# Four-layer image network with normalised convolutions, tanh mixing, attention and spectral convolution

A Trainium2 kernel in raw Bass, and a series of changes to it. Each change is traced through the code, then its result is given.

Each engine runs its own program, and semaphores alone order them. Many on-chip tiles are views of one buffer, `arena`, so tiles of different layers share columns. In layer 1 `pe` issues `spread` matmuls into PSUM and `act` applies `tanh`. Products by `dve` and the pool engine then fill an eight-slot `ring`, which `mix` on `pe` reads, and `sum_out` writes `lo`, which `sp` stores to `l1_dram`. `sp` loads the inputs of the later layers, `xd` and `ld`, with `tail_in`, and some layer-1 semaphores carry starting credits (`START`, `MIX_CREDIT` and others) so that the first waits pass.

## The inputs

The reference program's inputs, by name, type and shape:

~~~text
x: float32 [8, 32, 128, 128]
L0_conv_conv_w: float32 [32, 32, 3, 3]
L0_conv_conv_b: float32 [32]
L0_conv_bn_gamma: float32 [32]
L0_conv_bn_beta: float32 [32]
L0_conv_filt_x: float32 [1, 1, 3, 3]
L0_conv_filt_y: float32 [1, 1, 3, 3]
L1_conv_weight: float32 [32, 32, 3, 3]
L1_conv_bias: float32 [32]
L1_conv_op_w: float32 [81, 9]
L1_conv_op_b: float32 [81]
L2_conv_gate_w: float32 [1]
L2_conv_gate_b: float32 [1]
L3_conv_w1r: float32 [32, 32, 16, 16]
L3_conv_w1i: float32 [32, 32, 16, 16]
L3_conv_w2r: float32 [32, 32, 16, 16]
L3_conv_w2i: float32 [32, 32, 16, 16]
L3_conv_conv_w: float32 [32, 32, 3, 3]
L3_conv_conv_b: float32 [32]
~~~

## The kernel

This version passes the check below. Parts that the changes do not touch are left out, as marked.

~~~python
from contextlib import ExitStack
import concourse.bass as bass
from concourse import mybir
F32 = mybir.dt.float32
BF16 = mybir.dt.bfloat16
ALU = mybir.AluOpType
ACT = mybir.ActivationFunctionType
AX = mybir.AxisListType
B, C, H, W = 8, 32, 128, 128
P = 128
G = P // C
RB = H // G
PW = W + 2
PLANE = (H + 2) * PW
TAIL = 8
CR = 4
CHUNKS = RB // CR
SPAN = CR * PW
NPX = CR * W
TAPS = 9
STACKS = 3
COMBOS = 21
ITEMS = 2 * COMBOS
MODES = 16
KX = 2 * MODES
BIAS_ROWS = 3
PAIRS = [(0, 0), (1, 0), (2, 0), (0, 1), (1, 1), (0, 2)]
KROWS = BIAS_ROWS + TAPS * len(PAIRS)
ROWS2 = 64
GN_EPS = BN_EPS = 1e-5
MAG_EPS = 1e-6
SPREADS = 3
TRING = 8
START = 1
EVAC_CREDIT = 1
TANH_CREDIT = 2
DVE_CREDIT = 2
MIX_CREDIT = TRING // 2 - 1
SLOTS = CHUNKS * COMBOS
BATCH_ITEMS = 2 * SLOTS
LEAD = 3
QC = C // 4
XROWS = RB + 2
XSPAN = XROWS * PW
HALVES = 2
YPW = W + 4
POOL_ITEMS = BATCH_ITEMS // 3
DVE_ITEMS = BATCH_ITEMS - POOL_ITEMS
CONST = {}
# ... lines 50 to 54 left out
NCONST = _at
def pool_item(n):
    return n % SPREADS == 1
def pool_before(n):
    return (n + 1) // SPREADS
def dve_before(n):
    return n - pool_before(n)
def tap_pair(s, q):
    if s < 18:
        return (4 * (s // 9) + q, s % 9)
    k = 4 * (s - 18) + q
    return (8, k) if k < TAPS else None
def stack_of(s):
    return s // 9 if s < 18 else 2
class Ticks:
    def __init__(self, eng, sem):
        self.eng, self.sem, self.n = eng, sem, 0
    def inc(self, ins):
        ins.then_inc(self.sem, 1)
        self.n += 1
        return ins
    def wait(self):
        self.eng.wait_ge(self.sem, self.n)
def after(eng, sem, n):
    if n > 0:
        eng.wait_ge(sem, n)
def four_layers(nc, x, conv0_w, conv0_b, bn_gamma, bn_beta, filt_x, filt_y, conv1_w, mix1_w, conv1_b, op_rows,
                gate_w, gate_b, w1r, w1i, w2r, w2i, conv3_w, conv3_b, consts, out):
    def dram(name, shape, dt=F32):
        return nc.dram_tensor(name, shape, dt, kind="Internal")
    PADDED = C * PLANE + TAIL
# ... lines 86 to 95 left out
    def image_rows(t, b):
        return t.ap()[b:b + 1, 0:C * PLANE].rearrange("a (c h w) -> (a h) c w", c=C, w=PW)
    def image(t, b):
        return t[b].rearrange("c h w -> h c w")
    def window(t, b, first, n):
        planes = bass.AP(tensor=t, offset=b * PADDED, ap=[[PLANE, C], [RB * PW, G], [1, (RB - CR + 2) * PW + 2 + SPAN]])
        return planes[:, :, first:first + n]
    with ExitStack() as ctx:
        def sb(name, shape, dt=F32):
            return ctx.enter_context(nc.sbuf_tensor(name, shape, dt))
        def once(name):
            return ctx.enter_context(nc.semaphore(name))
        counted = []
        def sem(name):
            counted.append(once(name))
            return counted[-1]
        def two(name, make=once):
            return [make(name + "0"), make(name + "1")]
# ... lines 114 to 140 left out
        bn_m = sb("bn_m", [P, 2 * C])
        gam = sb("gam", [P, 2 * C])
        fil = sb("fil", [P, 2 * TAPS])
        f3 = sb("f3", [P, 9])
        f5 = sb("f5", [P, 5, 5])
        gate = sb("gate", [P, 2])
        gate_h = sb("gate_h", [P, 2])
        r2 = sb("r2", [P, W])
        rn = sb("rn", [P, W])
        ra = sb("ra", [P, W])
        rp = sb("rp", [P, 3, PW], BF16)
        gray = sb("gray", [P, W + 4])
        dog = sb("dog", [P, W + 2])
        cs = sb("cs", [P, 3, 2, 4, MODES, B])
        ps = ctx.enter_context(nc.psum_tensor("ps", [P, 8, NPX], F32))
        def part(at, n, rows=P):
            return arena[0:rows, at:at + n]
        def planes(at, width=W):
            return part(at, C * width).rearrange("p (c w) -> p c w", c=C)
        raw = [part(12288, 4096), part(16384, 4096)]
        xpad = [part(20480 + XSPAN * n, XSPAN).rearrange("p (r w) -> p r w", w=PW) for n in range(2)]
        ylo = part(29320, 2 * G * NPX).rearrange("p (a g n) -> p a g n", a=2, g=G)
        op_in = part(33416, COMBOS * P, KROWS)
        op_rest = part(36104, COMBOS * P, KROWS)
        shift = part(38792, 5 * P).rearrange("p (a n) -> p a n", a=5)
        bst = part(39432, B * CHUNKS * 6).rearrange("p (n s) -> p n s", s=6)
        halo = part(39816, 4 * W).rearrange("p (a e w) -> p a e w", a=2, e=2)
        xt = [planes(0), planes(4096)]
        yt = [planes(8192), planes(12288)]
        yp = [planes(16384, YPW), planes(30928, YPW)]
        xn1 = [planes(20608, PW), planes(35152, PW)]
        sqr = planes(24768)
        sq = part(28864, 2 * NPX).rearrange("p (a n) -> p a n", a=2)
        stack = part(16384, 2 * STACKS * G * SPAN).rearrange("p (a s g n) -> p a s g n", a=2, s=STACKS, g=G)
        ring = part(8192, TRING * 2 * NPX).rearrange("p (a n) -> p a n", a=TRING)
        lo = part(39312, 2 * NPX).rearrange("p (a n) -> p a n", a=2)
        xd = [planes(0), planes(8192)]
        ld = [planes(4096), planes(12288)]
        xn3 = [planes(16384, PW), planes(20544, PW)]
        cpad = [part(24704 + XSPAN * n, XSPAN).rearrange("p (r w) -> p r w", w=PW) for n in range(2)]
        lo3 = part(33544, 2 * G * NPX).rearrange("p (a g n) -> p a g n", a=2, g=G)
        z = part(37640, C * 2 * KX).rearrange("p (c r x) -> p c r x", c=C, r=2)
        wm = part(0, 4 * C * 64).rearrange("p (r t o m) -> p r t o m", r=2, t=2, o=C)
        ys = part(37640, 2048).rearrange("p (a b m) -> p a b m", a=8, b=B)
        v2 = part(0, C * B * 2 * MODES, KX).rearrange("p (o b m) -> p o b m", o=C, b=B)
        v2b = part(22592, C * 2 * MODES, KX).rearrange("p (o m) -> p o m", o=C)
        u = part(20544, 2048).rearrange("p (m n) -> p m n", m=C // 2)
        xe = [planes(8192), planes(24704)]
        le = [planes(12288), planes(16384)]
        def const(name, rows=P):
            a, b = CONST[name]
            return k[0:rows, a:b]
        dogm = const("dog").rearrange("p (a n) -> p a n", a=5)
        sobm = const("sobel").rearrange("p (a n) -> p a n", a=5)
        dftw = const("dft_w").rearrange("p (r n) -> p r n", r=2)
        idftw = const("idft_w")
        class Norm:
            def __init__(self, name):
                self.stats, self.mean, self.dev, self.var, self.shifted, self.root, self.ready, self.out = (
                    once(f"{name}_{s}") for s in ("stats", "mean", "dev", "var", "shifted", "root", "ready", "out"))
        gn0, gn1, gn2, gn3 = Norm("gn0"), Norm("gn1"), Norm("gn2"), Norm("gn3")
        const_loaded, shift_loaded, bias0_loaded, par_loaded, zero_ready, init_done, op_ready, op_copied, w0_loaded, w3_loaded = (once(n) for n in (
            "const_loaded", "shift_loaded", "bias0_loaded", "par_loaded", "zero_ready", "init_done", "op_ready", "op_copied", "w0_loaded", "w3_loaded"))
        border_done = once("border_done")
        step0, step1, step3 = once("step0"), once("step1"), once("step3")
        conv0_mm, conv0_evac, conv0_stat = (once(n) for n in ("conv0_mm", "conv0_evac", "conv0_stat"))
        x_loaded, y_stored = two("x_loaded"), two("y_stored")
        bn_dev, bn_mat, bn_var, bn_sd, bn_ready = (once(n) for n in ("bn_dev", "bn_mat", "bn_var", "bn_sd", "bn_ready"))
        xt_loaded, yt_loaded, x1_stored, xn1_stored, parts_stored, rows_stored = (two(n) for n in (
            "xt_loaded", "yt_loaded", "x1_stored", "xn1_stored", "parts_stored", "rows_stored"))
        relu_main, relu_done, c5_mm, c3_mm, c3_sq, c5_used, c3_used = (once(n) for n in (
            "relu_main", "relu_done", "c5_mm", "c3_mm", "c3_sq", "c5_used", "c3_used"))
        norm_sq, norm_sum, norm_root, norm_part, norm_split = (once(n) for n in ("norm_sq", "norm_sum", "norm_root", "norm_part", "norm_split"))
        stack_loaded, norms_loaded, l1_stored = (two(n, sem) for n in ("stack_loaded", "norms_loaded", "l1_stored"))
        spread_mm, tanh_done, prod_dve, prod_pool, mix_mm, sum_evac = (sem(n) for n in (
            "spread_mm", "tanh_done", "prod_dve", "prod_pool", "mix_mm", "sum_evac"))
        xd_loaded, ld_loaded, x3_stored, xn3_stored, cpad_loaded, l3_stored = (two(n) for n in (
            "xd_loaded", "ld_loaded", "x3_stored", "xn3_stored", "cpad_loaded", "l3_stored"))
        x2_done, gray_mm, gray_done, dog_mm, dog_copy, sob_mm, sob_sq, mag_sum, mag_root, att_tanh, gain_done, att_mul, x3_done = (once(n) for n in (
            "x2_done", "gray_mm", "gray_done", "dog_mm", "dog_copy", "sob_mm", "sob_sq", "mag_sum", "mag_root", "att_tanh", "gain_done", "att_mul", "x3_done"))
        wrap_ready, dfth_mm, dfth_copy, dftw_mm, dftw_copy, conv3_mm, conv3_evac = (once(n) for n in (
            "wrap_ready", "dfth_mm", "dfth_copy", "dftw_mm", "dftw_copy", "conv3_mm", "conv3_evac"))
        wm_loaded, spec_mm, spec_copy, spec_stored, spec_loaded = (once(n) for n in ("wm_loaded", "spec_mm", "spec_copy", "spec_stored", "spec_loaded"))
        xe_loaded, le_loaded, out_stored = two("xe_loaded", sem), two("le_loaded", sem), two("out_stored", sem)
        slice_done, idfth_mm, idfth_copy, idftw_mm, out_mul, out_done = (sem(n) for n in (
            "slice_done", "idfth_mm", "idfth_copy", "idftw_mm", "out_mul", "out_done"))
        def settle(eng):
            eng.nop(nofuse=True)
        block = ctx.enter_context(nc.Block())
        PARS = 11
        BORDERS = (2 * (2 + 1) + 3) * B
        HALF = CHUNKS // 2
        LOAD_STACK = 16 * 4 * STACKS
        SUM = 2 * SPREADS
        @block.sync
        def _(sp):
            def rows_in(tile, src, loaded):
                for h0 in (0, H // 2):
                    sp.dma_start(tile[h0:h0 + H // 2, :, :], src[h0:h0 + H // 2]).then_inc(loaded, 16)
            def x_in(b):
                own = x[b].rearrange("c (g r) w -> g c (r w)", g=G)
                rows = x[b].rearrange("c (g r) w -> g c r w", g=G)
                for g in range(G):
                    sp.dma_start(raw[b % 2][C * g:C * g + C, :], own[g]).then_inc(x_loaded[b % 2], 16)
                for g in range(1, G):
                    sp.dma_start(halo[C * g:C * g + C, b % 2, 0, :], rows[g - 1, :, RB - 1, :]).then_inc(x_loaded[b % 2], 16)
                    sp.dma_start(halo[C * g - C:C * g, b % 2, 1, :], rows[g, :, 0, :]).then_inc(x_loaded[b % 2], 16)
# ... lines 248 to 298 left out
            def stack_in(b, chunk):
                par = chunk % 2
                for j in range(4 * STACKS):
                    s, q = divmod(j, 4)
                    dy, dx = divmod(min(j, 8), 3)
                    sp.dma_start(stack[C * q:C * q + C, par, s, :, :],
                                 window(pad1, b, (chunk * CR + dy) * PW + dx, SPAN)).then_inc(stack_loaded[par], 16)
            def norms_in(b, chunk):
                par = chunk % 2
                rows = rows_dram.ap()[b].rearrange("k (i e n) -> k e i n", i=G // 2, e=2)
                for e in range(2):
                    sp.dma_start(norms[ROWS2 * e + BIAS_ROWS:ROWS2 * e + KROWS, par, :, :],
                                 rows[:, e, :, chunk * SPAN:chunk * SPAN + SPAN]).then_inc(norms_loaded[par], 16)
            for h in range(B + 1):
# ... lines 313 to 315 left out
                if h == B:
                    sp.wait_ge(c3_mm, 8 * (B - 1))
                    sp.wait_ge(xn1_stored[0], 16 * (B // 2))
                    sp.wait_ge(border_done, 16 * BORDERS)
                    sp.wait_ge(rows_stored[0], 16 * 18 * (B // 2))
                    norms_in(0, 0)
                    stack_in(0, 0)
                if h == 0:
                    continue
                par = (h - 1) % 2
                sp.wait_ge(gn1.stats, h)
                sp.dma_start(x1_dram[h - 1], xt[par]).then_inc(x1_stored[par], 16)
                sp.wait_ge(gn1.out, 4 * h)
                sp.dma_start(image_rows(pad1, h - 1)[1:H + 1], xn1[par]).then_inc(xn1_stored[par], 16)
                if h + 1 < B:
                    sp.wait_ge(x1_stored[par], 16 * ((h - 1) // 2 + 1))
                    rows_in(xt[par], image(x, h + 1), xt_loaded[par])
                shifted_norms(h - 1)
            for par in range(2):
                sp.wait_ge(xn1_stored[par], 16 * (B // 2))
                sp.wait_ge(x1_stored[par], 16 * (B // 2))
            def tail_in(t):
                sp.dma_start(xd[t % 2], x1_dram[t]).then_inc(xd_loaded[t % 2], 16)
                rows_in(ld[t % 2], image(l1_dram, t), ld_loaded[t % 2])
            for n in range(B * CHUNKS):
                if n + 1 < B * CHUNKS:
                    if n:
                        sp.wait_ge(mix_mm, START + MIX_CREDIT + n * COMBOS)
                    if n + 1 == CHUNKS:
                        sp.wait_ge(rows_stored[1], 16 * 18 * (B // 2))
                    norms_in((n + 1) // CHUNKS, (n + 1) % CHUNKS)
                    stack_in((n + 1) // CHUNKS, (n + 1) % CHUNKS)
                if n:
                    b, chunk = divmod(n - 1, CHUNKS)
                    sp.wait_ge(sum_evac, START + EVAC_CREDIT + n)
                    rows = l1_dram[b].rearrange("c (g r) w -> g c (r w)", g=G)[:, :, chunk * NPX:chunk * NPX + NPX]
                    sp.dma_start(rows, lo[:, (n - 1) % 2, :]).then_inc(l1_stored[(n - 1) % 2], 16)
                if n == CHUNKS + 4:
                    for par in range(2):
                        sp.wait_ge(l1_stored[par], START + 16 * HALF)
                    tail_in(0)
            sp.wait_ge(sum_evac, START + EVAC_CREDIT + B * CHUNKS)
            rows = l1_dram[B - 1].rearrange("c (g r) w -> g c (r w)", g=G)[:, :, RB * W - NPX:RB * W]
            sp.dma_start(rows, lo[:, 1, :]).then_inc(l1_stored[1], 16)
            for par in range(2):
                sp.wait_ge(l1_stored[par], START + 16 * HALF * B)
            sp.wait_ge(mix_mm, START + MIX_CREDIT + B * SLOTS)
            tail_in(1)
            def bands_out(t):
                bands = l3_dram[t].rearrange("c (g e j r) w -> e j c g (r w)", g=G, e=HALVES, j=4)
                for half in range(HALVES):
                    sp.wait_ge(conv3_evac, 2 * t + half + 1)
                    for j in range(4):
                        sp.dma_start(bands[half, j], lo3[C * j:C * j + C, half, :, :]).then_inc(l3_stored[half], 16)
            for t in range(B):
                par = t % 2
                if t >= 2:
                    bands_out(t - 2)
                sp.wait_ge(x3_done, 4 * (t + 1))
                sp.dma_start(x3_dram[t], xd[par]).then_inc(x3_stored[par], 16)
                sp.wait_ge(gn3.out, 4 * (t + 1))
                sp.wait_ge(wrap_ready, t + 1)
                rows = image_rows(pad3, t)
                sp.dma_start(rows[1:H + 1], xn3[par]).then_inc(xn3_stored[par], 16)
                sp.dma_start(rows[0:1], xn3[par][H - 1:H, :, :]).then_inc(xn3_stored[par], 16)
                sp.dma_start(rows[H + 1:H + 2], xn3[par][0:1, :, :]).then_inc(xn3_stored[par], 16)
                if t + 2 < B:
                    sp.wait_ge(x3_stored[par], 16 * (t // 2 + 1))
                    tail_in(t + 2)
                sp.wait_ge(xn3_stored[par], 48 * (t // 2 + 1))
                after(sp, conv3_mm, 2 * (t - 1))
                bands = bass.AP(tensor=pad3, offset=t * PADDED, ap=[[PLANE, C], [RB * PW, G], [1, XSPAN]])
                for g in range(G):
                    sp.dma_start(cpad[par][C * g:C * g + C, :, :].rearrange("p r w -> p (r w)"), bands[:, g, :]).then_inc(cpad_loaded[par], 16)
            sp.wait_ge(x3_stored[0], 16 * (B // 2))
            sp.wait_ge(gn3.out, 4 * (B - 1))
            for r, t, w in ((0, 0, w1r), (1, 0, w1i), (0, 1, w2r), (1, 1, w2i)):
                for q in range(4):
                    sp.dma_start(wm[C * q:C * q + C, r, t, :, :],
                                 w[:, :, 4 * q:4 * q + 4, :].rearrange("i o x y -> i o (x y)")).then_inc(wm_loaded, 16)
            for t in (B - 2, B - 1):
                bands_out(t)
# ... lines 398 to 422 left out
        def _(pe):
            def group_means(gn, n):
                pe.wait_ge(gn.stats, n + 1)
                after(pe, gn.shifted, n)
                for half, e in enumerate((1, 4)):
                    m = pe.matmul(ps[:, 4, 0:C], const("mean"), st[:, :, e], start=half == 0, stop=half == 1)
                m.then_inc(gn.mean, 1)
            def group_vars(gn, n):
                pe.wait_ge(gn.dev, n + 1)
                for half in range(2):
                    m = pe.matmul(ps[:, 4, 0:C], const("var"), dev[:, :, half], start=half == 0, stop=half == 1)
                m.then_inc(gn.var, 1)
# ... lines 435 to 446 left out
            def image_means(b):
                pe.wait_ge(gn0.stats, b + 1)
                after(pe, conv0_evac, 2 * (b - 1))
                pe.matmul(ps[:, 4, 0:1], const("same_o"), agg0[:, 0:1], start=True, stop=True).then_inc(gn0.mean, 1)
                pe.wait_ge(gn0.dev, b + 1)
                pe.matmul(ps[:, 5, 0:1], const("same_o"), col0[:, 2:3], start=True, stop=True).then_inc(gn0.var, 1)
            def conv0(b, half):
                pe.wait_ge(gn0.out, b + 1)
                after(pe, conv0_evac, 2 * b + half - 1)
                conv(w_conv0, xpad[b % 2], half, 4 * half).then_inc(conv0_mm, 1)
            image_means(0)
# ... lines 458 to 468 left out
            def filter5(h, n):
                pe.wait_ge(relu_done, 4 * h + n // 2 + 1)
                after(pe, c5_used, 8 * h + n - 1)
                for d in range(5):
                    m = pe.matmul(ps[:, n % 2, :], circ[:, d, :], yp[h % 2][:, 4 * n:4 * n + 4, 4 - d:4 - d + W], start=d == 0, stop=d == 4)
                m.then_inc(c5_mm, 1)
            def filter3(h, n):
                after(pe, c3_sq, 8 * h + n - 1)
                for d in range(3):
                    m = pe.matmul(ps[:, 2 + n % 2, :], circ[:, 5 + d, :], yp[h % 2][:, 4 * n:4 * n + 4, 4 - d:4 - d + W], start=d == 0, stop=d == 2)
                m.then_inc(c3_mm, 1)
# ... lines 480 to 493 left out
            def spread(b, n):
                chunk, s, half = n // ITEMS, n % ITEMS // 2, n % 2
                par, bank = chunk % 2, 2 * (n % SPREADS)
                if n % ITEMS == 0:
                    pe.wait_ge(norms_loaded[par], START + 32 * (b * HALF + chunk // 2 + 1))
                if pool_item(n):
                    pe.wait_ge(tanh_done, START + TANH_CREDIT + b * BATCH_ITEMS + n - SPREADS + 1)
# ... lines 501 to 508 left out
            def mix(b, c):
                chunk, s = divmod(c, COMBOS)
                par = chunk % 2
                if s == 0:
                    pe.wait_ge(stack_loaded[par], START + LOAD_STACK * (b * HALF + chunk // 2 + 1))
                    pe.wait_ge(sum_evac, START + b * CHUNKS + chunk)
                    for n in range(STACKS):
                        for g in range(G):
# ... lines 517 to 520 left out
                for g in range(G):
                    m = pe.matmul(ps[C * g:C * g + C, SUM + par, :], w_mix[:, s, :],
                                  ring[:, (2 * c + g // 2) % TRING, NPX * (g % 2):NPX * (g % 2) + NPX], start=False, stop=s == COMBOS - 1)
                m.then_inc(mix_mm, 1)
            def layer1(b, last=False):
                for c in range(SLOTS):
                    for n in (2 * (c + LEAD), 2 * (c + LEAD) + 1):
                        if n < BATCH_ITEMS:
                            spread(b, n)
                        elif not last:
                            spread(b + 1, n - BATCH_ITEMS)
                    mix(b, c)
# ... lines 533 to 537 left out
            def blur(t):
                pe.wait_ge(gray_done, t + 1)
                for d in range(5):
                    m = pe.matmul(ps[:, 5, W:2 * W], dogm[:, d, :], gray[:, d:d + W], start=d == 0, stop=d == 4)
                m.then_inc(dog_mm, 1)
            def sobel(t):
                pe.wait_ge(dog_copy, t + 1)
                for n, d in enumerate((0, 2)):
                    m = pe.matmul(ps[:, 5, 2 * W:3 * W], sobm[:, n, :], dog[:, d:d + W], start=n == 0, stop=n == 1)
                for d in range(3):
                    m = pe.matmul(ps[:, 5, 3 * W:4 * W], sobm[:, 2 + d, :], dog[:, d:d + W], start=d == 0, stop=d == 2)
                m.then_inc(sob_mm, 1)
            def dft_rows(t, n):
                pe.wait_ge(gn3.out, 4 * t + n + 1)
                after(pe, dfth_copy, 4 * t + n - 1)
                for c in range(QC * n, QC * n + QC):
                    at = 2 * KX * (c % QC)
                    m = pe.matmul(ps[:, 6 + n % 2, at:at + 2 * KX], xn3[t % 2][:, c, 1:W + 1], const("dft_h"), start=True, stop=True)
                m.then_inc(dfth_mm, 1)
            def dft_columns(t):
                pe.wait_ge(dfth_copy, 4 * (t + 1))
                after(pe, dftw_copy, 3 * t)
                for half in range(2):
                    for xx in range(4):
# ... lines 562 to 567 left out
            def gray_sum(t, n):
                pe.wait_ge(gn2.out, 4 * t + n + 1)
                if n == 0:
                    after(pe, att_tanh, t)
                for c in range(QC * n, QC * n + QC):
                    m = pe.matmul(ps[:, 5, 0:W], ident[:, :], xn3[t % 2][:, c, 1:W + 1], start=c == 0, stop=c == C - 1)
                if n == 3:
                    m.then_inc(gray_mm, 1)
            def conv3(t, half):
                if half == 0:
                    pe.wait_ge(cpad_loaded[t % 2], 64 * (t // 2 + 1))
                after(pe, conv3_evac, 2 * t + half)
                conv(w_conv3, cpad[t % 2], half, 0).then_inc(conv3_mm, 1)
            pe.wait_ge(w3_loaded, 16 * 3 * G)
            pe.wait_ge(shift_loaded, 32)
            pe.wait_ge(sum_evac, START + EVAC_CREDIT + B * CHUNKS)
            for t in range(B + 2):
                if t >= 2:
                    conv3(t - 2, 0)
                if t < B:
                    group_means(gn2, t)
                    group_vars(gn2, t)
                for n in range(4):
                    if 1 <= t <= B:
                        dft_rows(t - 1, n)
                    if t < B and n:
                        gray_sum(t, n - 1)
                if t < B:
                    gray_sum(t, 3)
                if 1 <= t <= B:
                    dft_columns(t - 1)
                if t < B:
                    blur(t)
                    sobel(t)
                if t >= 2:
                    conv3(t - 2, 1)
                if t < B:
                    after(pe, dftw_copy, 3 * t)
                    group_means(gn3, t)
                    group_vars(gn3, t)
            pe.wait_ge(wm_loaded, 16 * 16)
            pe.wait_ge(dftw_copy, 3 * B)
            pe.wait_ge(conv3_evac, 2 * B)
            for turn in range(4):
                for m_ in range(KX):
                    for q in range(4):
                        grp = (turn + q) % 4
                        x8, ky = 2 * grp + m_ // MODES, m_ % MODES
                        t, xx = divmod(x8, 4)
                        for r in range(2):
                            m = pe.matmul(ps[C * q:C * q + C, grp, 16 * m_:16 * m_ + 16], wm[C * q:C * q + C, r, t, :, xx * MODES + ky],
                                          cs[C * q:C * q + C, 1 - r:3 - r, t, xx, ky, :], start=r == 0, stop=r == 1)
            m.then_inc(spec_mm, 1)
            with pe.Fori(0, B) as b:
                pe.wait_ge(slice_done, START + b + 1)
                for half in range(2):
                    if half == 0:
                        pe.wait_ge(idfth_copy, START + 2 * b)
                    settle(pe)
                    for j in range(8 * half, 8 * half + 8):
                        for q in range(4):
                            c, s = 2 * j + q // 2, q % 2
                            m = pe.matmul(ps[C * q:C * q + C, j // 4, H * (j % 4):H * (j % 4) + H], v2b[:, c, :],
                                          const("idft_h", KX)[:, H * s:H * s + H], start=True, stop=True)
                    m.then_inc(idfth_mm, 1)
                for half in range(2):
                    pe.wait_ge(idfth_copy, START + 2 * b + half + 1)
                    if half == 0:
                        pe.wait_ge(out_mul, START + 8 * b)
                    else:
                        pe.wait_ge(out_mul, START + 8 * b + 4)
                    for c in range(16 * half, 16 * half + 16):
# ... lines 640 to 643 left out
        def _(act):
# ... lines 645 to 649 left out
            def band_out(image, tile, half, stored):
                bands = image.rearrange("c (g e j r) w -> e j c g (r w)", g=G, e=HALVES, j=4)
                for j in range(4):
                    act.dma_start(bands[half, j], tile[C * j:C * j + C, half, :, :]).then_inc(stored[half], 16)
            for b in range(B):
                for half in range(HALVES):
                    act.wait_ge(conv0_mm, 2 * b + half + 1)
                    after(act, y_stored[half], 64 * b)
                    after(act, conv0_stat, 2 * b + half - 1)
                    for n in range(2):
                        m = nc.scalar.activation(ylo[:, half, 2 * n:2 * n + 2, :].rearrange("p g n -> p (g n)"),
# ... lines 661 to 665 left out
            def group_root(gn, n):
                act.wait_ge(gn.shifted, n + 1)
                nc.scalar.activation(root[:, :], sd[:, :], ACT.Sqrt).then_inc(gn.root, 1)
            def normalise(gn, n, q, tile, src):
                act.wait_ge(gn.ready, n + 1)
                for c in range(QC * q, QC * q + QC):
                    m = nc.scalar.activation(tile[:, c, 1:W + 1], src[:, c, :], ACT.Identity,
                                             scale=rstd[:, n % 2, c:c + 1], bias=nmr[:, n % 2, c:c + 1])
                m.then_inc(gn.out, 1)
            def relu(h, q):
                if q == 0:
                    act.wait_ge(yt_loaded[h % 2], 32 * (h // 2 + 1))
                    after(act, c3_mm, 8 * (h - 1))
                for c in range(QC * q, QC * q + QC):
                    m = nc.scalar.activation(yp[h % 2][:, c, 4:YPW], yt[h % 2][:, c, :], ACT.Relu, scale=bn_a[:, c:c + 1], bias=bn_b[:, c:c + 1])
                m.then_inc(relu_main, 1)
                act.wait_ge(relu_main, 4 * h + q + 1)
                tile = yp[h % 2][:, QC * q:QC * q + QC, :]
                nc.scalar.copy(tile[:, :, 0:4], tile[:, :, W:YPW]).then_inc(relu_done, 1)
            def gradient(h, n):
                act.wait_ge(c3_mm, 8 * h + n + 1)
                after(act, c3_used, 8 * h + n - 1)
                nc.scalar.activation(sq[:, n % 2, :], ps[:, 2 + n % 2, :], ACT.Square).then_inc(c3_sq, 1)
            def squares(h, q):
                if q == 0:
                    after(act, norm_sum, 4 * h)
                act.wait_ge(gn1.out, 4 * h + q + 1)
                nc.scalar.activation(sqr[:, QC * q:QC * q + QC, :], xn1[h % 2][:, QC * q:QC * q + QC, 1:W + 1], ACT.Square).then_inc(norm_sq, 1)
            act.wait_ge(bn_ready, 1)
            for q in range(4):
                relu(0, q)
            for h in range(B + 1):
                for n in range(8):
                    if h < B:
                        gradient(h, n)
                    if n == 0 and h:
                        group_root(gn1, h - 1)
                    if n % 2 and h + 1 < B:
                        relu(h + 1, n // 2)
                    if n in (1, 2) and h:
                        if n == 1:
                            after(act, xn1_stored[(h - 1) % 2], 16 * ((h - 1) // 2))
                        for q in (2 * n - 2, 2 * n - 1):
                            normalise(gn1, h - 1, q, xn1[(h - 1) % 2], xt[(h - 1) % 2])
                    if n in (3, 4) and h:
                        for q in (2 * n - 6, 2 * n - 5):
                            squares(h - 1, q)
                    if n == 6 and h:
                        act.wait_ge(norm_sum, 4 * h)
                        after(act, norm_split, h - 1)
                        nc.scalar.activation(rn[:, :], r2[:, :], ACT.Sqrt).then_inc(norm_root, 1)
            def tanh(b, n):
                act.wait_ge(spread_mm, START + b * BATCH_ITEMS + n + 1)
                bank = 2 * (n % SPREADS)
                spread_out = ps[:, bank:bank + 2, :].rearrange("p a n -> p (a n)")
                if pool_item(n):
                    act.wait_ge(mix_mm, START + b * SLOTS + n // 2)
                    nc.scalar.activation(ring[:, n % TRING, :], spread_out, ACT.Tanh).then_inc(tanh_done, 1)
                else:
                    nc.scalar.activation(spread_out, spread_out, ACT.Tanh).then_inc(tanh_done, 1)
            with act.Fori(0, B) as b:
                for n in range(BATCH_ITEMS):
                    tanh(b, n)
            act.wait_ge(mix_mm, START + MIX_CREDIT + B * SLOTS)
            for par in range(2):
                act.wait_ge(l1_stored[par], START + 16 * HALF * B)
            def dft_out(t, n):
                act.wait_ge(dfth_mm, 4 * t + n + 1)
                if n == 0:
                    after(act, dftw_mm, t)
                nc.scalar.copy(z[:, QC * n:QC * n + QC, :, :].rearrange("p c r x -> p (c r x)"), ps[:, 6 + n % 2, :]).then_inc(dfth_copy, 1)
            def spectrum(t):
                act.wait_ge(dftw_mm, t + 1)
                sp_ = ps[:, 4, 256:256 + 8 * 2 * MODES].rearrange("p (x r y) -> p r x y", x=8, r=2)
                for n, (r, sign) in enumerate(((1, -1.0), (0, 1.0), (1, 1.0))):
                    nc.scalar.activation(cs[:, n, :, :, :, t:t + 1].rearrange("p t x y b -> p (t x) (y b)"),
                                         sp_[:, r, :, :], ACT.Copy, scale=sign).then_inc(dftw_copy, 1)
            def conv3_out(t, half):
                act.wait_ge(conv3_mm, 2 * t + half + 1)
                after(act, l3_stored[half], 64 * t)
                for n in range(2):
                    m = nc.scalar.activation(lo3[:, half, 2 * n:2 * n + 2, :].rearrange("p g n -> p (g n)"),
                                             ps[:, 2 * n:2 * n + 2, :].rearrange("p a n -> p (a n)"),
                                             ACT.Identity, bias=bias[:, 2:3])
                m.then_inc(conv3_evac, 1)
            for t in range(B + 2):
                if t < B:
                    group_root(gn2, t)
                    after(act, xn3_stored[t % 2], 48 * (t // 2))
                    after(act, dfth_mm, 4 * (t - 1))
                for q in range(4):
                    if t < B:
# ... lines 758 to 799 left out
        def product(eng, b, n):
# ... lines 801 to 803 left out
            if n % ITEMS < SPREADS:
                eng.wait_ge(stack_loaded[par], START + LOAD_STACK * (b * HALF + chunk // 2 + 1))
            pixels = stack[:, par, stack_of(s), 2 * half:2 * half + 2, :].rearrange("p g (r w) -> p (g r) w", w=PW)[:, :, 0:W]
            slot = ring[:, n % TRING, :].rearrange("p (r w) -> p r w", w=W)
            if pool_item(n):
                return eng.tensor_tensor(slot, slot, pixels, ALU.mult)
# ... lines 810 to 832 left out
        def _(dve):
            def quarter(tile, q):
                return tile[:, QC * q:QC * q + QC, :]
            def group_stats(tile, c0, n):
                for c in range(c0, c0 + n):
                    m = nc.vector.bn_stats(st[:, c, :], tile[:, c, :])
                return m
# ... lines 840 to 852 left out
            def group_shift(gn, n):
                dve.wait_ge(gn.var, n + 1)
                nc.vector.tensor_scalar(sd[:, :], ps[:, 4, 0:C], GN_EPS, None, ALU.add).then_inc(gn.shifted, 1)
            def group_scale(gn, n, t):
                dve.wait_ge(gn.root, n + 1)
                t.inc(nc.vector.reciprocal(rstd[:, n % 2, :], root[:, :]))
                t.wait()
                nc.vector.scalar_tensor_tensor(out=nmr[:, n % 2, :], in0=mu[:, :], scalar=-1.0, in1=rstd[:, n % 2, :],
                                               op0=ALU.mult, op1=ALU.mult).then_inc(gn.ready, 1)
# ... lines 862 to 869 left out
            def image_norm(b):
                par = b % 2
                dve.wait_ge(x_loaded[par], 16 * (3 * G - 2) * (b // 2 + 1))
                for n in range(8):
                    m = nc.vector.bn_stats(st[:, n, :], raw[par][:, NPX * n:NPX * n + NPX])
                t.inc(m)
                t.wait()
# ... lines 877 to 896 left out
            def image_stats(b):
                for half in range(HALVES):
                    dve.wait_ge(conv0_evac, 2 * b + half + 1)
                    for g in range(G):
                        m = nc.vector.bn_stats(bst[:, (HALVES * b + half) * G + g, :], ylo[:, half, g, :])
                    m.then_inc(conv0_stat, 1)
# ... lines 903 to 1001 left out
            def channel_sums(h, q):
                dve.wait_ge(norm_sq, 4 * h + 4)
                nc.vector.tensor_reduce(r2[:, 32 * q:32 * q + 32], sqr[:, :, 32 * q:32 * q + 32].rearrange("p c w -> p w c"),
                                        AX.X, ALU.add).then_inc(norm_sum, 1)
# ... lines 1006 to 1014 left out
                t.wait()
                t.inc(nc.vector.tensor_copy(rp[:, 1, 1:W + 1], ra[:, :]))
                t.wait()
                t.inc(nc.vector.tensor_tensor(r2[:, :], ra[:, :], rp[:, 1, 1:W + 1], ALU.subtract))
                t.wait()
                nc.vector.tensor_copy(rp[:, 2, 1:W + 1], r2[:, :]).then_inc(norm_split, 1)
            for h in range(B + 1):
                if h:
                    group_deviations(gn1, h - 1, t)
                for n in range(8):
                    if n == 1 and h:
                        group_shift(gn1, h - 1)
                        group_scale(gn1, h - 1, t)
                    if h < B:
                        curvature(h, n)
                    if n in (4, 5) and h:
                        for q in (2 * n - 8, 2 * n - 7):
                            channel_sums(h - 1, q)
                    if n == 7 and h:
                        norm_parts(h - 1)
            def sum_out(b, chunk):
                par = chunk % 2
                dve.wait_ge(mix_mm, START + MIX_CREDIT + b * SLOTS + (chunk + 1) * COMBOS)
                dve.wait_ge(l1_stored[par], START + 16 * (b * HALF + chunk // 2))
                nc.vector.tensor_scalar(lo[:, par, :], ps[:, SUM + par, :], bias[:, 1:2], None, ALU.add).then_inc(sum_evac, 1)
            def layer1(b, first=False):
                for n in range(BATCH_ITEMS):
                    if not pool_item(n):
                        product(nc.vector, b, n).then_inc(prod_dve, 1)
                    if n % ITEMS == 8:
                        if n > ITEMS:
                            sum_out(b, n // ITEMS - 1)
                        elif not first:
                            sum_out(b - 1, CHUNKS - 1)
            layer1(0, True)
            with dve.Fori(1, B) as b:
                layer1(b)
            sum_out(B - 1, CHUNKS - 1)
            t = Ticks(dve, step3)
            def tail_sum(i):
                for q in range(4):
                    if q == 0:
                        dve.wait_ge(xd_loaded[i % 2], 16 * (i // 2 + 1))
                        dve.wait_ge(ld_loaded[i % 2], 32 * (i // 2 + 1))
                    nc.vector.tensor_tensor(quarter(xd[i % 2], q), quarter(xd[i % 2], q), quarter(ld[i % 2], q), ALU.add).then_inc(x2_done, 1)
                for q in range(4):
                    dve.wait_ge(x2_done, 4 * i + q + 1)
                    m = group_stats(xd[i % 2], QC * q, QC)
                m.then_inc(gn2.stats, 1)
            def attention(i):
                tile = xn3[i % 2]
                dve.wait_ge(sob_sq, i + 1)
                nc.vector.scalar_tensor_tensor(out=ra[:, :], in0=r2[:, :], scalar=MAG_EPS, in1=rn[:, :], op0=ALU.add, op1=ALU.add).then_inc(mag_sum, 1)
                dve.wait_ge(att_tanh, i + 1)
                nc.vector.tensor_scalar(ra[:, :], r2[:, :], 0.5, 1.5, ALU.mult, ALU.add).then_inc(gain_done, 1)
                dve.wait_ge(gain_done, i + 1)
                gain = ra[:, :].rearrange("p (a w) -> p a w", a=1).to_broadcast([P, QC, W])
                for q in range(4):
                    nc.vector.tensor_tensor(quarter(ld[i % 2], q), tile[:, QC * q:QC * q + QC, 1:W + 1], gain, ALU.mult).then_inc(att_mul, 1)
                for q in range(4):
                    dve.wait_ge(att_mul, 4 * i + q + 1)
                    nc.vector.tensor_tensor(quarter(xd[i % 2], q), quarter(xd[i % 2], q), quarter(ld[i % 2], q), ALU.add).then_inc(x3_done, 1)
                for q in range(4):
                    dve.wait_ge(x3_done, 4 * i + q + 1)
                    m = group_stats(xd[i % 2], QC * q, QC)
                m.then_inc(gn3.stats, 1)
            tail_sum(0)
            for i in range(B):
                group_deviations(gn2, i, t)
# ... lines 1084 to 1103 left out
                            def pick(tile):
                                return tile[:, 16 * half:16 * half + 16, :].rearrange("p (n q) w -> p n q w", q=4)[:, :, q, :]
# ... lines 1106 to 1109 left out
def _by_column(w_oikk):
    import numpy as np
    return np.transpose(w_oikk, (3, 1, 2, 0)).reshape(3 * C, 3, C)
def _stacked(w_oikk):
    import numpy as np
    w = np.transpose(w_oikk.reshape(C, C, TAPS), (2, 1, 0))
    r = np.zeros((4, C, STACKS, C), w.dtype)
    for j in range(TAPS):
        r[j % 4, :, j // 4, :] = w[j]
    return r.reshape(P, STACKS, C)
def _constants():
    import numpy as np
    k = np.zeros((P, NCONST + 5 * P), np.float64)
    def put(name, a):
        lo, hi = CONST[name]
        k[:a.shape[0], lo:hi] = a
    h = np.arange(P)
    put("mean", np.full((P, P), 1.0 / (2 * H)))
# ... lines 1128 to 1148 left out
    put("idft_w", np.tile(np.concatenate([cw, -sw, -sw, -cw], 0), (2, 1)))
# ... lines 1150 to 1152 left out
def kernel(**inputs):
# ... lines 1154 to 1170 left out
    tile4 = lambda a: np.tile(a.reshape(C, 1), (G, 1))
# ... lines 1172 to 1183 left out
    for name, a in arrays.items():
        a = np.ascontiguousarray(a)
        given["in_" + name] = a
        args.append(nc.dram_tensor("in_" + name, a.shape, mybir.dt.from_np(a.dtype), kind="ExternalInput").ap())
    args.append(nc.dram_tensor("out_0", (B, C, H, W), F32, kind="ExternalOutput").ap())
# ... lines 1189 to 1192 left out
~~~

## The check

Each version is built for the chip and then run in the instruction-level simulator with its race detector on. The run must end, and the outputs must be finite and agree with the reference within bounds. A version can fail by a data race (a PSUM bank conflict among them), a semaphore race, a deadlock, NaN or inf, wrong values, a read of memory that it has not written, or a refusal by the build. The simulator fills memory that was never written with NaN and refuses most reads of bytes that still belong to an earlier tile.

## Change 1, to the kernel above

~~~diff
--- before.py
+++ after.py
@@ -172,8 +172,8 @@
         sqr = planes(24768)
         sq = part(28864, 2 * NPX).rearrange("p (a n) -> p a n", a=2)
         stack = part(16384, 2 * STACKS * G * SPAN).rearrange("p (a s g n) -> p a s g n", a=2, s=STACKS, g=G)
-        ring = part(8192, TRING * 2 * NPX).rearrange("p (a n) -> p a n", a=TRING)
-        lo = part(39312, 2 * NPX).rearrange("p (a n) -> p a n", a=2)
+        ring = part(30944, TRING * 2 * NPX).rearrange("p (a n) -> p a n", a=TRING)
+        lo = part(39136, 2 * NPX).rearrange("p (a n) -> p a n", a=2)
         xd = [planes(0), planes(8192)]
         ld = [planes(4096), planes(12288)]
         xn3 = [planes(16384, PW), planes(20544, PW)]
@@ -350,17 +350,17 @@
                     sp.wait_ge(sum_evac, START + EVAC_CREDIT + n)
                     rows = l1_dram[b].rearrange("c (g r) w -> g c (r w)", g=G)[:, :, chunk * NPX:chunk * NPX + NPX]
                     sp.dma_start(rows, lo[:, (n - 1) % 2, :]).then_inc(l1_stored[(n - 1) % 2], 16)
-                if n == CHUNKS + 4:
+                if n in (2 * CHUNKS + 4, 3 * CHUNKS + 4):
+                    t = n // CHUNKS - 2
                     for par in range(2):
-                        sp.wait_ge(l1_stored[par], START + 16 * HALF)
-                    tail_in(0)
+                        sp.wait_ge(l1_stored[par], START + 16 * HALF * (t + 1))
+                    tail_in(t)
             sp.wait_ge(sum_evac, START + EVAC_CREDIT + B * CHUNKS)
             rows = l1_dram[B - 1].rearrange("c (g r) w -> g c (r w)", g=G)[:, :, RB * W - NPX:RB * W]
             sp.dma_start(rows, lo[:, 1, :]).then_inc(l1_stored[1], 16)
             for par in range(2):
                 sp.wait_ge(l1_stored[par], START + 16 * HALF * B)
             sp.wait_ge(mix_mm, START + MIX_CREDIT + B * SLOTS)
-            tail_in(1)
             def bands_out(t):
                 bands = l3_dram[t].rearrange("c (g e j r) w -> e j c g (r w)", g=G, e=HALVES, j=4)
                 for half in range(HALVES):
@@ -1046,6 +1046,7 @@
                             sum_out(b, n // ITEMS - 1)
                         elif not first:
                             sum_out(b - 1, CHUNKS - 1)
+            dve.wait_ge(xn1_stored[1], 16 * (B // 2))
             layer1(0, True)
             with dve.Fori(1, B) as b:
                 layer1(b)
~~~

The change moves `ring` to higher and `lo` to lower `arena` columns, issues `tail_in(0)` and `tail_in(1)` inside the layer-1 loop, and makes `dve` wait on `xn1_stored[1]` before `layer1`. Two things are to be checked: whether every `tanh` write by `act` into a `ring` slot over `xn1[1]` follows that tile's last store, and whether `xd[1]` and `ld[1]` are free when `tail_in(1)` fills them.

`xn1[1]` fills columns 35152 to 39312. Slots of 1024 columns start at 30944, so slots 4 to 7 lie over it. The four odd images add 16 each to `xn1_stored[1]`, and `dve` waits for 64, the last store. That store needs `gn1.out` at 32, from `normalise`, and no layer-1 work.

The first `tanh` write there is item 4, which waits on `spread_mm` for five spreads. Among them `spread(0, 3)` overwrites bank 0, where item 0's in-place tanh is kept for `product(nc.vector, 0, 0)`. The kernel above passes the race detector with that reuse, so `spread(0, 3)` follows this product's `prod_dve`. The product now follows the `dve` wait, so item 4 follows the store.

`xd[1]` and `ld[1]` fill 8192 to 16384, which layer 0 used as `yt`. `relu` reads `yt` on `act`, ahead of every `tanh`. At n = 28 `sp` waits for `l1_stored` at 129 in both parities, sixteen finished chunks, so those columns are free and `l1_dram[1]` is complete. `tail_sum(1)` waits for 16 and 32, exactly one call's increments.

Verdict: it passes the check.

Result: the version passed the check.

## Change 2, to the kernel above

~~~diff
--- before.py
+++ after.py
@@ -172,8 +172,8 @@
         sqr = planes(24768)
         sq = part(28864, 2 * NPX).rearrange("p (a n) -> p a n", a=2)
         stack = part(16384, 2 * STACKS * G * SPAN).rearrange("p (a s g n) -> p a s g n", a=2, s=STACKS, g=G)
-        ring = part(8192, TRING * 2 * NPX).rearrange("p (a n) -> p a n", a=TRING)
-        lo = part(39312, 2 * NPX).rearrange("p (a n) -> p a n", a=2)
+        ring = part(30944, TRING * 2 * NPX).rearrange("p (a n) -> p a n", a=TRING)
+        lo = part(39136, 2 * NPX).rearrange("p (a n) -> p a n", a=2)
         xd = [planes(0), planes(8192)]
         ld = [planes(4096), planes(12288)]
         xn3 = [planes(16384, PW), planes(20544, PW)]
@@ -714,6 +714,7 @@
                         act.wait_ge(norm_sum, 4 * h)
                         after(act, norm_split, h - 1)
                         nc.scalar.activation(rn[:, :], r2[:, :], ACT.Sqrt).then_inc(norm_root, 1)
+            act.wait_ge(xn1_stored[1], 16 * (B // 2))
             def tanh(b, n):
                 act.wait_ge(spread_mm, START + b * BATCH_ITEMS + n + 1)
                 bank = 2 * (n % SPREADS)
@@ -1046,6 +1047,7 @@
                             sum_out(b, n // ITEMS - 1)
                         elif not first:
                             sum_out(b - 1, CHUNKS - 1)
+            dve.wait_ge(xn1_stored[1], 16 * (B // 2))
             layer1(0, True)
             with dve.Fori(1, B) as b:
                 layer1(b)
~~~

The change moves `ring` to higher and `lo` to lower `arena` columns and makes both `act` and `dve` wait on `xn1_stored[1]` before layer 1. Two things are to be checked: whether every write to `ring` and `lo` follows the last store of `xn1[1]`, and whether `cpad[1]`, `lo3` and `z` are written only after the last reads of `ring` and `lo`.

`xn1[1]` fills columns 35152 to 39312, so slots 4 to 7 and the first 176 columns of `lo[0]` share it. Four odd images store from it at 16 each, and both new waits ask for `16 * (B // 2)`, which is 64. On `act` the wait precedes the first `tanh`; on `dve` it precedes `layer1`, with its products and `sum_out`. The pool engine's `eng.tensor_tensor(slot, slot, pixels, ALU.mult)` reads what `tanh` put in that slot, so it comes later still. The last store needs `gn1.out` at 32; `normalise` and `group_scale` stand ahead of the two waits, so both end.

`cpad[1]` fills 29124 to 33544, `lo3` runs on to 37640 and `z` to 39688. `sp` writes `cpad[1]` after waiting for `mix_mm` at 1 + 3 + 1344 = 1348, every `mix` that reads `ring`. `act` writes `lo3` and `z` after the same wait and after `l1_stored` at 1 + 16 * 4 * 8 = 513 in each parity, every store from `lo`. `tail_in(1)` still follows the loop, so `tail_sum(1)` receives its load.

Verdict: it passes the check.

Result: the version passed the check.

## Change 3, on top of change 1

~~~diff
--- before.py
+++ after.py
@@ -714,6 +714,7 @@
                         act.wait_ge(norm_sum, 4 * h)
                         after(act, norm_split, h - 1)
                         nc.scalar.activation(rn[:, :], r2[:, :], ACT.Sqrt).then_inc(norm_root, 1)
+            act.wait_ge(xn1_stored[1], 16 * (B // 2))
             def tanh(b, n):
                 act.wait_ge(spread_mm, START + b * BATCH_ITEMS + n + 1)
                 bank = 2 * (n % SPREADS)
@@ -1046,7 +1047,6 @@
                             sum_out(b, n // ITEMS - 1)
                         elif not first:
                             sum_out(b - 1, CHUNKS - 1)
-            dve.wait_ge(xn1_stored[1], 16 * (B // 2))
             layer1(0, True)
             with dve.Fori(1, B) as b:
                 layer1(b)
~~~

The change moves the wait on `xn1_stored[1]` from `dve`, before `layer1`, to `act`, before its first `tanh`. Two things are to be checked: whether each `product` that `dve` writes into `ring` over `xn1[1]` is ordered behind the wait of `act` through `tanh_done`, and whether `xn1_stored[1]` reaches its count without needing any `tanh`.

Slots 4 to 7 of `ring`, columns 35040 to 39136, lie over `xn1[1]`, and `lo[0]` covers its last 176 columns. In the first pass items 4 and 7 are written by `tanh` and items 5 and 6 by `dve`. A `dve` item is first transformed in PSUM by `nc.scalar.activation(spread_out, spread_out, ACT.Tanh).then_inc(tanh_done, 1)`, and its `product` consumes that result. The version it starts from passes the race detector, so each such `product` follows its `tanh` through `tanh_done`. Every `tanh` now follows the wait of `act` for 64, four odd-image stores of 16. `sum_out(0, 0)`, the first write of `lo[0]`, waits for 21 mixes and also follows.

The last increment comes from the store of image 7 by `sp`, after `gn1.stats` at 8 and `gn1.out` at 32. The 32 is four `normalise` calls for each of eight images, all on `act` ahead of the wait. The last `gn1.ready` they wait for comes from `group_scale` in the h = 8 turn of `dve`, ahead of `layer1`. No `tanh` is needed, so the wait ends.

Verdict: it passes the check.

Result: the version passed the check.

## Change 4, on top of change 1

~~~diff
--- before.py
+++ after.py
@@ -172,8 +172,8 @@
         sqr = planes(24768)
         sq = part(28864, 2 * NPX).rearrange("p (a n) -> p a n", a=2)
         stack = part(16384, 2 * STACKS * G * SPAN).rearrange("p (a s g n) -> p a s g n", a=2, s=STACKS, g=G)
-        ring = part(30944, TRING * 2 * NPX).rearrange("p (a n) -> p a n", a=TRING)
-        lo = part(39136, 2 * NPX).rearrange("p (a n) -> p a n", a=2)
+        ring = part(8192, TRING * 2 * NPX).rearrange("p (a n) -> p a n", a=TRING)
+        lo = part(39312, 2 * NPX).rearrange("p (a n) -> p a n", a=2)
         xd = [planes(0), planes(8192)]
         ld = [planes(4096), planes(12288)]
         xn3 = [planes(16384, PW), planes(20544, PW)]
@@ -714,6 +714,7 @@
                         act.wait_ge(norm_sum, 4 * h)
                         after(act, norm_split, h - 1)
                         nc.scalar.activation(rn[:, :], r2[:, :], ACT.Sqrt).then_inc(norm_root, 1)
+            act.wait_ge(xn1_stored[1], 16 * (B // 2))
             def tanh(b, n):
                 act.wait_ge(spread_mm, START + b * BATCH_ITEMS + n + 1)
                 bank = 2 * (n % SPREADS)
~~~

The change returns `ring` and `lo` to their earlier `arena` columns, keeps both `tail_in` calls inside the layer-1 loop, and makes `act` also wait on `xn1_stored[1]` before its first `tanh`. Two things are to be checked: whether `xn1_stored[1]` reaches its count without needing any `tanh`, and whether the columns of `xd[1]` and `ld[1]` are out of use when `tail_in(1)` fills them.

Four stores of odd images bring `xn1_stored[1]` to 64. The last needs `gn1.stats` at 8 and `gn1.out` at 32, and the `normalise` calls that give the 32 stand on `act` ahead of the new wait. No `tanh` is needed, so this place holds.

`ring = part(8192, TRING * 2 * NPX)` puts slots 0 to 3 on columns 8192 to 12288, which are `xd[1]`, and slots 4 to 7 on `ld[1]`. At n = 28, t = 28 // 8 - 2 = 1, and `sp` issues `tail_in(1)`. Before it `sp` has waited for `mix_mm` at 1 + 3 + 28 * 21 = 592, `sum_evac` at 30 and `l1_stored` at 129.

The `mix_mm` count covers 588 of the 1344 mixes, the ones of chunks 0 to 27. Before `sum_out(3, 3)`, the last one that `sum_evac` at 30 counts, `dve` refills slot 0 with item 176, so `mix(3, 84)`, which reads item 168 there, has ended too. Chunk 28 is then running: `mix(3, 85)` reads slot (2 * 85) % 8 = 2, columns 10240 to 11264, inside `xd[1]`. Nothing `sp` waited for includes that read, so the load can write while `pe` reads. Later `tanh` and `product` writes would also destroy the loaded tiles before `tail_sum(1)`, but the load meets the chunk 28 reads first.

Verdict: it fails with a data race.

Result: the version failed with a data race.

~~~text
RaceCondition: Single-core race (core 0)
WRITE(arena) without proper synchronization with prior op READ(arena) which is PE instruction #7943, but this WRITE is only synchronized with PE instructions through #7940. The current op is SDMA packets on HWDGE queue of SP (qSPDynamicHW) engines 0,1,2,3,4,5,6,7,8,9,10,11,12,13,14,15 (#831 on engine 0).
Prior Instruction I-6881 :  PE Matmult wait:S[prod_pool]>=R[PE_tmp_6860] out=[dt.float32@ps_set+3072:[[4096, 32], [1, 512]]] in=[dt.float32@arena_set+10240:[[40960, 128], [1, 512]], dt.float32@w_mix_set+32:[[672, 128], [1, 32]]] start_tensor_calc=False stop_tensor_calc=False tile_size=(128, 32) tile_position=(0, 0) 
[cut]
~~~
